# A change to a kernel

A Trainium2 kernel in raw Bass. Each change is traced through the code before it is run; then its result is given, and at the end why.

## The inputs

From the reference program:

~~~python
kernel_name = 'mk_macaron_d1_jaxref_r8_fdc081'
_drawn_inputs = setup_inputs
def setup_inputs(seed: int=0):
    np.random.seed(seed)
    _w = jnp.asarray
    def _L0_attn_setup():
        import jax, jax.numpy as jnp
        import numpy as np
        EMBED_DIM = 128
        NUM_HEADS = 16
        HEAD_DIM = EMBED_DIM // NUM_HEADS
        MASKED = True
        key = jax.random.key(seed)
        ks = jax.random.split(key, 9)
        B, S, E = (4, 256, EMBED_DIM)
        sc = 1.0 / np.sqrt(E)
        return {'x': jax.random.normal(ks[0], (B, S, E), jnp.float32), 'wq': jax.random.normal(ks[1], (E, E), jnp.float32) * sc, 'bq': jax.random.normal(ks[2], (E,), jnp.float32) * 0.02, 'wk': jax.random.normal(ks[3], (E, E), jnp.float32) * sc, 'bk': jax.random.normal(ks[4], (E,), jnp.float32) * 0.02, 'wv': jax.random.normal(ks[5], (E, E), jnp.float32) * sc, 'bv': jax.random.normal(ks[6], (E,), jnp.float32) * 0.02, 'wo': jax.random.normal(ks[7], (E, E), jnp.float32) * sc, 'bo': jax.random.normal(ks[8], (E,), jnp.float32) * 0.02}
    _L0_attn_in = _L0_attn_setup()
    def _L0_ffn_setup():
        import jax, jax.numpy as jnp
        import numpy as np
        N_EXP = 8
        TOP_K = 2
        CAPACITY_FACTOR = 1.25
        key = jax.random.key(seed)
        ks = jax.random.split(key, 5)
        B, T, D = (4, 128, 128)
        H = 4 * D
        E = N_EXP
        x = jax.random.normal(ks[0], (B, T, D), jnp.float32)
        gate_w = jax.random.normal(ks[1], (D, E), jnp.float32) * 0.02
        c_fc = jax.random.normal(ks[2], (E, D, H), jnp.float32) * 0.02
        fc_bias = jnp.zeros((E, 1, H), jnp.float32)
        c_proj = jax.random.normal(ks[3], (E, H, D), jnp.float32) * 0.02
        proj_bias = jnp.zeros((E, 1, D), jnp.float32)
        return dict(x=x, gate_w=gate_w, c_fc=c_fc, fc_bias=fc_bias, c_proj=c_proj, proj_bias=proj_bias)
    _L0_ffn_in = _L0_ffn_setup()
    _d = {'L0_attn_x': _L0_attn_in['x'], 'L0_attn_wq': _L0_attn_in['wq'], 'L0_attn_bq': _L0_attn_in['bq'], 'L0_attn_wk': _L0_attn_in['wk'], 'L0_attn_bk': _L0_attn_in['bk'], 'L0_attn_wv': _L0_attn_in['wv'], 'L0_attn_bv': _L0_attn_in['bv'], 'L0_attn_wo': _L0_attn_in['wo'], 'L0_attn_bo': _L0_attn_in['bo'], 'L0_ffn_gate_w': _L0_ffn_in['gate_w'], 'L0_ffn_c_fc': _L0_ffn_in['c_fc'], 'L0_ffn_fc_bias': _L0_ffn_in['fc_bias'], 'L0_ffn_c_proj': _L0_ffn_in['c_proj'], 'L0_ffn_proj_bias': _L0_ffn_in['proj_bias']}
    _x0 = _d['L0_attn_x']
    _d['L0_attn_x'] = jax.random.normal(jax.random.fold_in(jax.random.key(seed), 1), (4, 1024, 128), dtype=_x0.dtype)
    del _x0
    return _d
def setup_inputs(seed=0):
    import zlib
    import numpy as np
    out = dict(_drawn_inputs(seed))
    spreads = {'L0_ffn_fc_bias': (0.0, 0.452), 'L0_ffn_proj_bias': (0.0, 0.1)}
    factors = {'L0_attn_bq': 8.0, 'L0_attn_bk': 8.0, 'L0_attn_bo': 2.694}
    for name, (base, spread) in spreads.items():
        noise = np.random.default_rng([zlib.crc32(name.encode()), seed]).standard_normal(out[name].shape)
        drawn = base * np.exp(spread * noise) if base else spread * noise
        out[name] = jnp.asarray(drawn.astype(out[name].dtype))
    for name, factor in factors.items():
        out[name] = (out[name] * factor).astype(out[name].dtype)
    return out
~~~

## The kernel

This version passes the check below. Parts that the changes do not touch are left out, as marked.

~~~python
import concourse.bass as bass
from concourse import mybir
from contextlib import ExitStack
def macaron_block_kernel(nc, x, wq, bq, wk, bk, wv, bv, wo, bo, gate_w, c_fc, fc_bias, c_proj, proj_bias, out):
    f32, bf16, i32 = mybir.dt.float32, mybir.dt.bfloat16, mybir.dt.int32
    ALU, ACT, AX = mybir.AluOpType, mybir.ActivationFunctionType, mybir.AxisListType
    P = 128
    B, S, D = x.shape
    N = B * S
    E, _, F = c_fc.shape
    FB = F // P
    T = S // P
    NT = N // P
    NH, DH = 16, D // 16
    TOPK = 2
    CAP = int(1.25 * N * TOPK / E)
    CT = CAP // P
    EPS = 1e-5
    NEG = -3.0e38
    ROW = D + 4
    C_ID, C_P0, C_P1 = D, D + 1, D + 2
    SKIP = 1.0e6
    HS = 4
    NG = NH // HS
# ... lines 25 to 38 left out
    def unit_queries(u, last=False):
# ... lines 40 to 46 left out
    HB = T // 2
# ... lines 48 to 55 left out
        for _, segs, row, col in full:
            for pair in range(2):
                MUNITS.append((hf, pair, segs, row, col, False))
        for segs, row, col in ends:
# ... lines 60 to 116 left out
    TAIL = ["r_t0", ("ctx1", NG - 1), "r_lg0", "o_t1", "o_p1", "r_rk0", "r_t1", "r_lg1", "r_rk1"]
    TAIL_AT = len(PRO) + len(FIRST_USES) + (B - 2) * len(MID_USES) + len(LAST_USES)
    xf = x.rearrange("b s d -> (b s) d")
# ... lines 120 to 125 stand in the diff
    k_stack = nc.dram_tensor("k_stack", [B * NH * KS, S], bf16, kind="Internal").ap()
    max_rows = nc.dram_tensor("max_rows", [2 * 3 * HS, HALF], bf16, kind="Internal").ap()
    whole = ExitStack()
    with whole:
# ... lines 130 to 133 left out
        def sem(name):
            return whole.enter_context(nc.semaphore(name))
# ... lines 136 to 140 left out
        before = sb("before", [P, P], bf16)
        onesb = sb("onesb", [P, P], bf16)
        zero = sb("zero", [P, CT * ROW])
# ... lines 144 to 148 left out
        slot_of = sb("slot_of", [P, CT])
# ... lines 150 to 155 left out
        is_first = sb("is_first", [P, E, CT])
# ... lines 157 to 179 left out
        xT = sb("xT", [P, S])
# ... lines 181 to 194 left out
        row_ix = [sb("row_ix", [P, TOPK, T], i32)]
        scattered = [sem("scattered")]
        rows_free = sem("rows_free")
# ... lines 198 to 203 stand in the diff
        def wait_apart(eng, s, n):
            wait(eng, s, n)
            if not isinstance(n, int):
                eng.sem_inc(passed, 1)
        def pairs(eng, count, body):
            body(0, 0)
            body(0, 1)
            if count > 1:
                with eng.Fori(1, count) as h:
                    body(h, 0)
                    body(h, 1)
# ... lines 215 to 279 left out
        def router_second(step):
# ... lines 281 to 290 left out
            nc.vector.tensor_tensor(gap[:], top[:, :, 1], top[:, :, 0], ALU.subtract).then_inc(r_hot, 1)
# ... lines 292 to 330 left out
        def router_scatter(pool, buf, n):
            k, t = divmod(n, T)
            nc.gpsimd.indirect_dma_start(bucket[:, :], bass.IndirectOffsetOnAxis(ap=row_ix[buf][:, k, t:t + 1], axis=0),
                                         rows[buf][:, t, :], None, bounds_check=E * 4 * CAP - 1,
                                         oob_is_err=False).then_inc(scattered[buf], 16)
        WINDOW_STEPS = 3
        def router_windows(dve, s, at):
            nc.vector.tensor_scalar(seconds[:], taken[:, 1, :], float(CAP), None, ALU.min)
            nc.vector.tensor_scalar(firsts[:], taken[:, 0, :], float(CAP), None, ALU.min).then_inc(s, 1)
            dve.wait_ge(s, at + 1)
            nc.vector.tensor_tensor(total[:], firsts[:], taken[:, 1, :], ALU.add)
            nc.vector.tensor_tensor(window[:], e_base[:], firsts[:], ALU.subtract)
            nc.vector.tensor_tensor(is_first[:], slot_of[:, None, :].broadcast_to([P, E, CT]),
                                    firsts[:, :, None].broadcast_to([P, E, CT]), ALU.is_lt).then_inc(s, 1)
            dve.wait_ge(s, at + 2)
            nc.vector.tensor_tensor(is_used[:], slot_of[:, None, :].broadcast_to([P, E, CT]),
                                    total[:, :, None].broadcast_to([P, E, CT]), ALU.is_lt).then_inc(s, 1)
        def row_of(table, e):
# ... lines 349 to 361 stand in the diff
                wfc = [sbe(f"wfc{tag}{i}", [P, F]) for i in range(2)]
                wpj = [sbe(f"wpj{tag}{i}", [P, FB, D]) for i in range(2)]
                bfc = [sbe(f"bfc{tag}{i}", [P, FB]) for i in range(2)]
                bpj = [sbe(f"bpj{tag}{i}", [P, D]) for i in range(2)]
                xbT = [sbe(f"xbT{tag}{i}", [P, CAP]) for i in range(2)]
                hT = [sbe(f"hT{tag}{i}", [P, FB, 512]) for i in range(2)]
                ys = [sbe(f"ys{tag}{i}", [P, CT, D]) for i in range(2)]
                pw = sbe(f"pw{tag}", [P, CT])
# ... lines 370 to 375 stand in the diff
                def _(sp):
                    def load_rows(e, q, at):
                        wait_apart(sp, t_full, NC * (e - 1))
                        wait_apart(sp, e_chain, EXPERT_STEPS * (e - 1))
                        sp.dma_start(xb[q][:], bucket[bass.ds(at, CAP), :].rearrange("(t p) c -> p t c", p=P)
                                     ).then_inc(rows_ld[q], 16)
                    def load_weights(e, q):
                        wait_apart(sp, y_done, NC * (e - 1))
                        sp.dma_start(wfc[q][:], c_fc.rearrange("e d f -> (e d) f")[bass.ds(e * D, D), :]
                                     ).then_inc(w_ld[q], 16)
                        sp.dma_start(wpj[q][:], c_proj.rearrange("e f d -> (e f) d")[bass.ds(e * F, F), :]
                                     .rearrange("(b p) d -> p b d", p=P)).then_inc(w_ld[q], 16)
                        sp.dma_start(bpj[q][:], proj_bias.rearrange("e o d -> (e o) d")[bass.ds(e, 1), :]
                                     .broadcast_to([P, D])).then_inc(w_ld[q], 16)
                    def load(h, q):
# ... lines 391 to 397 stand in the diff
                        t0, n = CHUNKS[g]
                        if g == 0:
                            pe.wait_ge(rows_ld[q], 16 * use + 16)
                        wait(pe, t_evac, NC * e + g - 1)
                        for t in range(n):
                            i = nc.tensor.transpose(t_bank[(g + NC * q) % 2][:, t * P:(t + 1) * P],
                                                    xb[q][:, t0 + t, 0:D], ident[:])
                        i.then_inc(t_full, 1)
                    def up(c, cc, q, e):
                        t0, n = CHUNKS[cc]
                        pe.wait_ge(t_evac, NC * e + cc + 1)
                        for b in range(FB):
                            wait(pe, h_done, FB * (c - 1) + b + 1)
                            nc.tensor.matmul(h_bank[b][:, 0:n * P], wfc[q][:, b * P:(b + 1) * P],
                                             xbT[q][:, t0 * P:(t0 + n) * P], start=True, stop=True).then_inc(h_full, 1)
                    def down(c, cc, q):
                        t0, n = CHUNKS[cc]
                        par = (cc + NC * q) % 2
                        pe.wait_ge(h_done, FB * (c + 1))
                        wait(pe, y_done, c - 1)
# ... lines 418 to 421 left out
                        i.then_inc(y_full, 1)
                    def expert(e, q, use, more):
# ... lines 424 to 428 left out
                        if more:
                            transposes(e + 1, 1 - q, use + q, 0)
                        up(c + 2, 2, q, e)
                        if more:
                            transposes(e + 1, 1 - q, use + q, 1)
                        down(c + 1, 1, q)
                        if more:
# ... lines 436 to 441 left out
                    with nc.tensor.Fori(1, E // 2 - 1) as h:
# ... lines 443 to 447 left out
                def _(act):
                    def gelus(h, q):
                        e = 2 * h + q
                        for cc, (t0, n) in enumerate(CHUNKS):
                            c = NC * e + cc
                            par = (cc + NC * q) % 2
                            if cc == 0:
                                act.wait_ge(e_chain, EXPERT_STEPS * e + 1)
                            wait(act, y_full, c - 1)
                            for b in range(FB):
                                act.wait_ge(h_full, FB * c + b + 1)
# ... lines 459 to 464 stand in the diff
                        t0, n = CHUNKS[g]
                        dve.wait_ge(t_full, NC * e + g + 1)
                        if g == 0:
# ... lines 468 to 486 stand in the diff
                        step.end()
                    def weighted(e, q, cc):
# ... lines 489 to 491 left out
                        dve.wait_ge(y_full, c + 1)
                        y = ys[q][:, t0:t0 + n, :]
                        nc.vector.tensor_tensor(y, y_bank[par][:, 0:n * P].rearrange("p (t d) -> p t d", d=D),
                                                bpj[q][:, None, :].broadcast_to([P, n, D]), ALU.add).then_inc(y_done, 1)
                        dve.wait_ge(y_done, c + 1)
# ... lines 497 to 503 stand in the diff
                            if more:
                                turned(e + 1, 1 - q, g)
# ... lines 506 to 510 left out
                    expert(1, 1, 0, True)
                    with nc.vector.Fori(1, E // 2 - 1) as h:
                        expert(2 * h, 0, h, True)
# ... lines 514 to 538 stand in the diff
                             "gap_ok", "exp_ok", "rk_full", "place_ok", "a_eq", "a_num", "b_hot", "table_full", "slot_ok",
                             "d_chain"))
        got = [[sem(f"got{i}{g}") for g in range(NC)] for i in range(2)]
        w1_ld = [sem(f"w1_ld{i}") for i in range(2)]
        y_st = [sem(f"y_st{i}") for i in range(2)]
        bucket_zero, xn_st = sem("bucket_zero"), sem("xn_st")
        gate_mm, gate_ok, s_edge = sem("gate_mm"), sem("gate_ok"), sem("s_edge")
        s_sel = sem("s_sel")
        tr_full, tr_evac, up_full, up_done, dn_full, dn_done, bias_ok = (
            sem(n) for n in ("tr_full", "tr_evac", "up_full", "up_done", "dn_full", "dn_done", "bias_ok"))
        with ExitStack() as part:
# ... lines 550 to 554 left out
            xT1 = [sb1(f"xT1{i}", [P, S]) for i in range(2)]
# ... lines 556 to 581 left out
            xe = [sb1(f"xe{i}", [P, CT, D]) for i in range(2)]
# ... lines 583 to 588 left out
            ye = [sb1(f"ye{i}", [P, CT, D]) for i in range(2)]
# ... lines 590 to 592 left out
            def x_bank(b, half):
                return bank[2 * (b % 2) + half]
            @block.sync
# ... lines 596 to 602 stand in the diff
                    sp.dma_start(w_up[q][:], c_fc[e]).then_inc(w1_ld[q], 16)
                    sp.dma_start(w_dn[q][:], c_proj[e].rearrange("(b p) d -> p b d", p=P)).then_inc(w1_ld[q], 16)
                    sp.dma_start(b_dn[q][:], proj_bias[e].broadcast_to([P, D])).then_inc(w1_ld[q], 16)
                load_weights(0)
                load_weights(1)
                for b in range(B):
                    sp.wait_ge(r_rows, b + 1)
                    sp.dma_start(xn_rows[b * S:(b + 1) * S, :].rearrange("(t p) d -> p t d", p=P), xrow[b][:]
                                 ).then_inc(xn_st, 16)
                sp.wait_ge(s_zero, 1)
                for e in range(E):
                    for side in range(2):
                        at = 4 * CAP * e + (1 + side) * CAP
                        sp.dma_start(bucket[at:at + CAP, :].rearrange("(p r) c -> p (r c)", p=P), zero[:]
# ... lines 617 to 628 left out
            def _(pool):
                nc.gpsimd.iota(iota_i[:, 0:CT], pattern=[[P, CT]], base=0, channel_multiplier=1)
# ... lines 631 to 673 left out
                for e in range(E):
                    q = e % 2
                    wait(pool, tr_full, NC * (e - 1))
                    if e > 0:
                        pool.wait_ge(up_full, FB * (NC * (e - 1) + (2 if e == 1 else 1)))
                    for g, (t0, n) in enumerate(CHUNKS):
                        for t in range(t0, t0 + n):
                            nc.gpsimd.indirect_dma_start(
                                xe[q][:, t, :], None, xn_rows[:, :],
                                bass.IndirectOffsetOnAxis(ap=slot_tok[:, e * CT + t:e * CT + t + 1], axis=0),
                                bounds_check=N - 1, oob_is_err=False).then_inc(got[q][g], 16)
# ... lines 685 to 688 left out
            def _(dve):
# ... lines 690 to 697 left out
                nc.vector.memset(half_neg[:], -0.5)
                nc.vector.memset(taken1[0][:], 0.0)
                nc.vector.memset(zero[:], 0.0).then_inc(s_zero, 1)
# ... lines 701 to 707 stand in the diff
                    dve.wait_ge(x_stat, 2 * b + 1)
                    for t in range(T):
                        i = nc.vector.bn_aggr(mv1[:, b * T + t, :], st1[:, b * T + t, :])
# ... lines 711 to 725 left out
                nc.vector.tensor_copy(slot_of[:], iota_i[:, 0:CT])
# ... lines 727 to 738 left out
                def choose(c):
# ... lines 740 to 756 left out
                    nc.vector.tensor_tensor(gap1[:, ts], top1[:, ts, 1], top1[:, ts, 0], ALU.subtract).then_inc(gap_ok, 1)
# ... lines 758 to 806 left out
                tab = [t[:, 0:2 * SLOTS].rearrange("p (w s) -> p w s", w=2) for t in tab_bank]
# ... lines 808 to 827 left out
                def turned(e, q, g):
                    t0, n = CHUNKS[g]
                    dve.wait_ge(tr_full, NC * e + g + 1)
                    if g == 0:
                        wait(dve, dn_full, NC * (e - 1))
                        wait(dve, up_done, FB * NC * (e - 1))
                        nc.vector.tensor_copy(b_up[q][:], bias_up[:, bass.ds(e * FB, FB)]).then_inc(bias_ok, 1)
                    nc.vector.tensor_copy(xeT[q][:, t0 * P:(t0 + n) * P],
                                          t_bank[(g + NC * q) % 2][:, 0:n * P]).then_inc(tr_evac, 1)
                def biased(e, q, use, cc):
# ... lines 838 to 840 left out
                    if cc == 0:
                        wait(dve, y_st[q], 16 * NC * use)
# ... lines 843 to 864 left out
            def _(act):
# ... lines 866 to 880 left out
                def turned1(b):
                    wait(act, lg_full, b - 1)
# ... lines 883 to 892 left out
                def numbers(c):
                    act.wait_ge(a_eq, c + 1)
                    for t in range(U):
                        i = nc.scalar.activation(a_tok[c][:, t, :, 1, :], a_one[c][:, t, :, :], ACT.Copy,
                                                 scale=float(c * U + t))
                    i.then_inc(a_num, 1)
                numbers(0)
                numbers(1)
# ... lines 901 to 903 left out
                def gelus(h, q):
                    e = 2 * h + q
                    for cc, (t0, n) in enumerate(CHUNKS):
# ... lines 907 to 910 left out
                        wait(act, dn_full, c - 1)
# ... lines 912 to 915 left out
                pairs(nc.scalar, E // 2, gelus)
            @block.tensor
            def _(pe):
# ... lines 919 to 925 stand in the diff
                            i = nc.tensor.transpose(x_bank(b, half)[:, t * P:(t + 1) * P], xin[b][:, 4 * half + t, :], ident[:])
                        i.then_inc(xt_full, 1)
# ... lines 928 to 947 left out
                def table(c):
# ... lines 949 to 975 left out
                def transposes(e, q, use, g):
                    t0, n = CHUNKS[g]
                    pe.wait_ge(got[q][g], 16 * n * use + 16 * n)
                    wait(pe, tr_evac, NC * e + g - 1)
# ... lines 980 to 983 left out
                def up(c, cc, q, e):
                    t0, n = CHUNKS[cc]
                    pe.wait_ge(tr_evac, NC * e + cc + 1)
                    for b in range(FB):
                        wait(pe, up_done, FB * (c - 1) + b + 1)
                        nc.tensor.matmul(h_bank[b][:, 0:n * P], w_up[q][:, b * P:(b + 1) * P],
                                         xeT[q][:, t0 * P:(t0 + n) * P], start=True, stop=True).then_inc(up_full, 1)
                def down(c, cc, q):
# ... lines 992 to 994 left out
                    wait(pe, dn_done, c - 1)
# ... lines 996 to 1000 left out
                def expert(e, q, use, more, first=False):
# ... lines 1002 to 1013 left out
                    if more:
# ... lines 1015 to 1021 left out
                with nc.tensor.Fori(1, E // 2 - 1) as h:
# ... lines 1023 to 1026 left out
        m_full, m_done, s_full, e_done, masked, pv_done, o_done, c_full, c_evac, parts_ok, v_copied = (
            sem(n) for n in ("m_full", "m_done", "s_full", "e_done", "masked", "pv_done", "o_done", "c_full", "c_evac",
                             "parts_ok", "v_copied"))
        qa_ld = [sem(f"qa_ld{i}") for i in range(2)]
        qb_ld = [sem(f"qb_ld{i}") for i in range(2)]
        kp_ld = [sem(f"kp_ld{i}") for i in range(NG)]
        max_ld = [[sem(f"max_ld{hf}{i}") for i in range(2)] for hf in range(2)]
        max_st, x1_ld, x2_ld, x2_st, x2_bias, stack_st = (
            sem(n) for n in ("max_st", "x1_ld", "x2_ld", "x2_st", "x2_bias", "stack_st"))
# ... lines 1036 to 1041 stand in the diff
        l_chain = [sem(f"l_chain{i}") for i in range(2)]
        f_chain, f_var, f_rstd, f_norm, q0_st, k0_st, st_full, st_evac = (
            sem(n) for n in ("f_chain", "f_var", "f_rstd", "f_norm", "q0_st", "k0_st", "st_full", "st_evac"))
        y_got = [sem(f"y_got{i}") for i in range(2)]
        y_scaled, y_first, x1_ok, x1_st, y_ix = (sem(n) for n in ("y_scaled", "y_first", "x1_ok", "x1_st", "y_ix"))
        with ExitStack() as part:
            sba = maker(part)
            qa = [sba(f"qa{i}", [P, HS // 2, S], bf16) for i in range(2)]
            qb = [sba(f"qb{i}", [P, HS // 2, S], bf16) for i in range(2)]
            kp = [sba(f"kp{i}", [P, HS // 2, S], bf16) for i in range(NG)]
# ... lines 1052 to 1054 left out
            o_sb = sba("o_sb", [P, S])
            ctx = sba("ctx", [P, T, D])
            ctxT = sba("ctxT", [P, S])
# ... lines 1058 to 1061 left out
            xnT = sba("xnT", [P, S])
            x2 = sba("x2", [P, T, D])
            parts = [[sba(f"{n}{j}", [P, S], bf16) for j in range(3)] for n in ("qp", "kq")]
# ... lines 1065 to 1112 left out
            def store_pieces(eng, which, h0, h1, done):
                stack, order = ((q_stack, Q_PART), (k_stack, K_PART))[which]
                for j in range(3):
                    eng.wait_ge((part_one, rest_ok, split_ok)[j], 3 + which)
                    for c in range(len(order)):
                        if order[c] == j:
                            dst = stack[0:NH * KS, :].rearrange("(h c d) n -> c h d n", h=NH, d=DH)[c]
                            eng.dma_start(dst[h0:h1], parts[which][j][h0 * DH:h1 * DH, :]).then_inc(done, 16)
            @block.sync
            def _(sp):
                def load_stack(dst, stack, b, g, done):
                    src = stack[bass.ds(b * NH * KS + g * HS * KS, HS * KS), :].rearrange("(i s r) n -> s r i n", s=2, r=KS)
                    for s in range(2):
                        sp.dma_start(dst(s), src[s]).then_inc(done, 16)
# ... lines 1127 to 1130 left out
                def step(bt, g):
                    b, at = bt.b, bt.at
                    n, p = NG * b + g, g % 2
                    more = not (bt.final and g == NG - 1)
                    if g == 0:
                        if not bt.final:
                            wait_apart(sp, n_done, b + 1)
                            wait_apart(sp, x1_st, 16 * (b + 1))
                            sp.dma_start(x1[:], xf[bass.ds((b + 1) * S, S), :].rearrange("(t p) d -> p t d", p=P)
                                         ).then_inc(x1_ld, 16)
                        if not bt.first:
                            wait_apart(sp, r_rows, B + b - 1)
                            sp.dma_start(x2[:], mid[bass.ds((b - 1) * S, S), :].rearrange("(t p) d -> p t d", p=P)
                                         ).then_inc(x2_ld, 16)
                    if more:
                        wait_apart(sp, s_full, NS * n)
                        nb, ng = (b, g + 1) if g < NG - 1 else (b + 1, 0)
                        load_q(qb[1 - p], nb, ng, qb_ld[1 - p])
                    move(at[("max0", g)], 1 if is_last(b, g) else 0, b, g, 2 * n + 1)
                    if g == 1 and not bt.first:
                        store_x2(at, b - 1)
                    if g == 2 and not bt.first:
                        wait_apart(sp, x2_st, 16 * b)
                    if g == 2 and not bt.final:
                        store_stacks(b + 1)
                    if not (bt.final and g >= 2):
                        nb, ng = (b, g + 2) if g < 2 else (b + 1, g - 2)
                        if g >= 2:
                            wait_apart(sp, stack_st, STORES * (b + 2))
                        load_q(qa[p], nb, ng, qa_ld[p])
# ... lines 1161 to 1166 stand in the diff
                def move(use, hf, b, g, k):
                    par = g % 2
                    wait_apart(sp, c_evac, use + 1)
# ... lines 1170 to 1177 left out
                def store_stacks(b):
                    wait_apart(sp, split_ok, 4 * (b + 1))
                    for stack, tiles, order in ((q_stack, parts[0], Q_PART), (k_stack, parts[1], K_PART)):
                        for c, j in enumerate(order):
                            dst = stack[bass.ds(b * NH * KS, NH * KS), :].rearrange("(h c d) n -> c h d n", h=NH, d=DH)[c]
# ... lines 1183 to 1189 stand in the diff
                sp.dma_start(x1[:], xf[0:S, :].rearrange("(t p) d -> p t d", p=P)).then_inc(x1_ld, 16)
                store_x1(0)
                store_pieces(sp, 0, 0, 2 * HS, q0_st)
# ... lines 1193 to 1201 left out
                sweep(nc.sync, step)
                b = B - 1
                wait_apart(sp, r_rows, B + b)
# ... lines 1205 to 1210 stand in the diff
                    (kind, k), same = slot_before(entry, more)
                    if not same and first:
                        pe.wait_ge(m_done, max(m for m in range(NM) if m % 3 == SLOT[entry]) + 1)
                    elif kind == "score":
                        wait(pe, e_done, NS * (n if same else n - 1) + k + 1)
                    else:
                        wait(pe, m_done, NM * (n + 1 if same else n) + k + 1)
                def score(par, g, n, u, pair):
                    last = n == NG * B - 1
                    hf, kb = units_of(last)[u]
                    q0, w = unit_queries(u, last)
# ... lines 1222 to 1251 left out
                def values(par, n, u):
                    last = n == NG * B - 1
# ... lines 1254 to 1256 left out
                    if u in (0, turn_at):
                        wait(pe, o_done, 2 * n + u // turn_at)
                        if u == 0:
                            pe.wait_ge(v_copied, n + 1)
                    if u in masked_of(last):
                        pe.wait_ge(masked, len(MASKED) * n + masked_of(last).index(u) + 1)
# ... lines 1263 to 1270 left out
                def bank_free(use):
                    wait(pe, c_evac, use)
# ... lines 1273 to 1326 left out
                def step(bt, g):
                    b, at = bt.b, bt.at
                    n, par = NG * b + g, g % 2
                    more = not (bt.final and g == NG - 1)
                    nb, ng = (b, g + 1) if g < NG - 1 else (b + 1, 0)
                    pe.wait_ge(qb_ld[par], LOADS * uses_of(b, g))
                    for u in range(NU):
                        if u in (0, second_from(is_last(b, g))):
                            pe.wait_ge(max_ld[units_of(is_last(b, g))[u][0]][par], 32 * uses_of(b, g))
                        first = bt.first and g == 0
                        m0, m1 = M_FROM[u], M_FROM[u + 1]
                        for pair in range(2):
                            slot_free(("score", 2 * u + pair), n, more, first)
                            score(par, g, n, u, pair)
                            if pair == 1:
                                if u >= LAG:
                                    values(par, n, u - LAG)
                                elif not first:
                                    values(1 - par, n - 1, NU - LAG + u)
                            if more and m0 + pair < m1:
                                slot_free(("max", m0 + pair), n, more, first)
                                maxima(ng, nb, m0 + pair, SLOT["max", m0 + pair])
                        if u == 1:
                            max_rows_of(at[("max0", g)], n, 1)
                        if u == 2 and ("ctx0", g - 1) in at:
                            context(at[("ctx0", g - 1)], n - 1, 0)
                        if g == 0 and not bt.first and 3 <= u <= 6:
                            out_task(at, ("o_t0", "o_t1", "o_p0", "o_p1")[u - 3], b - 1)
                        if g == 1 and not bt.final and 3 <= u <= 7:
                            norm_task(at, ("x_t0", "x_t1", "q0", "q1", "k0")[u - 3], b + 1)
                        if g == 2 and not bt.first and 3 <= u <= 5:
                            out_task(at, ("r_t0", "r_t1", "r_lg")[u - 3], b - 1)
                        if g == 3 and not bt.final and 3 <= u <= 4:
                            norm_task(at, ("v0", "v1")[u - 3], b + 1)
                        if u == U_MA and more:
                            max_rows_of(at[("max1", g + 1)], n + 1, 0)
                        if u == 9 and g == 1 and not bt.final:
                            norm_task(at, "k1", b + 1)
                        if u == 9 and g == 2 and not bt.first:
                            out_task(at, "r_rk", b - 1)
                        if u == NU - 1 and not is_last(b, g):
                            context(at[("ctx1", g)], n, 1)
                        if is_last(b, g) and u == 6:
                            context(at[("ctx0", g)], n, 0)
                        if is_last(b, g) and 7 <= u <= 8:
                            out_task({"o_t0": at["l_t0"], "o_p0": at["l_p0"]}, ("o_t0", "o_p0")[u - 7], b)
# ... lines 1373 to 1420 left out
                for m in range(NM):
                    wait(pe, m_done, m - 2)
# ... lines 1423 to 1445 left out
            def _(act):
# ... lines 1447 to 1449 left out
                def take_max(use, k, hf):
                    wait(act, max_st, 16 * k)
                    take(use, m_rows[hf][:], m_bank[0:MR, 0:P])
                def take_o(n, hf, read):
                    last = n == NG * B - 1
                    act.wait_ge(pv_done, NU * n + (second_from(last) if hf != last else NU))
                    wait(act, c_full, read)
                    nc.scalar.copy(o_sb[:, hf * HALF:(hf + 1) * HALF], o_bank).then_inc(o_done, 1)
                def first_part(use, b, which, half, src):
                    act.wait_ge(c_full, use + 1)
                    if half == 0:
                        wait(act, stack_st, STORES * b)
# ... lines 1462 to 1495 left out
                def step(bt, g):
                    b, at = bt.b, bt.at
                    n = NG * b + g
                    more = not (bt.final and g == NG - 1)
                    for u in range(NU):
                        q0, w = unit_queries(u, is_last(b, g))
                        for pair in range(2):
                            if pair == 0:
                                wait(act, pv_done, NU * n + u - PTS + 1)
                            act.wait_ge(s_full, NS * n + 2 * u + pair + 1)
                            nc.scalar.activation(pt[u % PTS][:, 2 * pair:2 * pair + 2, 0:w],
                                                 ring[SLOT["score", 2 * u + pair]][:, :, 0:w], ACT.Exp,
                                                 scale=SCALE).then_inc(e_done, 1)
                        if u == LAG - 1 and not (bt.first and g == 0):
                            take_o(n - 1, 0, at[("max0", g)])
                        if u == 1:
                            take_max(at[("max0", g)], 2 * n + 1, 1 if is_last(b, g) else 0)
                        if g == 0 and not bt.first and 3 <= u <= 4:
                            out_take(at, ("o_t0", "o_t1")[u - 3])
                        if g == 1 and not bt.final and 3 <= u <= 7:
                            norm_task(at, ("x_t0", "x_t1", "q0", "q1", "k0")[u - 3], b + 1)
                        if g == 1 and not bt.final and u in (6, 7, 8, 10):
                            k = (6, 7, 8, 10).index(u)
                            second_part(at[("q0", "q1", "k0", "k1")[k]], k // 2, k % 2, k % 2)
                        if g == 2 and not bt.first and 3 <= u <= 4:
                            out_take(at, ("r_t0", "r_t1")[u - 3])
                        if g == 0 and not bt.final and u >= 10:
                            norm(b + 1, (u - 10) * T // 2, (u - 9) * T // 2)
                        if g == 1 and not bt.first and 1 <= u <= 2:
                            norm_out(b - 1, (u - 1) * T // 2, u * T // 2)
                        if u == T + LAG - 1 and not is_last(b, g):
                            take_o(n, 1, at[("max0", g)] + 1)
                        if is_last(b, g) and u == T // 2 + LAG - 1:
                            take_o(n, 0, at[("ctx0", g - 1)] + 1)
                        if is_last(b, g) and u == 7:
                            out_take({"o_t0": at["l_t0"]}, "o_t0")
                        if u == U_MA and more:
                            take_max(at[("max1", g + 1)], 2 * n + 2, 0 if n + 1 == NG * B - 1 else 1)
                        if u == 9 and g == 1 and not bt.final:
                            norm_task(at, "k1", b + 1)
                        if u == 9 and g == 2 and not bt.first:
                            router_exp(act, b - 1)
# ... lines 1538 to 1565 left out
            def _(dve):
                def reduce(n, m, slot):
                    last = n == NG * B - 1
                    hf, pair, segs, row, col, diag = munits_of(last)[m]
# ... lines 1570 to 1578 left out
                    if m in (first_maxima(last) - 1, NM - 1):
                        wait(dve, parts_ok, 2 * n - hf)
# ... lines 1581 to 1641 left out
                def third_part(which, half):
                    s = slice(half * 512, half * 512 + 512)
                    dve.wait_ge(rest_ok, 2 * half + which + 1)
                    nc.vector.tensor_tensor(parts[which][2][:, s], rest[:, which, :], parts[which][1][:, s],
                                            ALU.subtract).then_inc(split_ok, 1)
                def remainder(use, b, which, half, src):
# ... lines 1648 to 1650 left out
                    wait(dve, split_ok, k - 1)
                    nc.vector.scalar_tensor_tensor(rest[:, slot, :], src, (bq_c, bk_c)[which][:],
                                                   parts[which][0][:, half * 512:half * 512 + 512],
                                                   ALU.add, ALU.subtract).then_inc(c_evac, 1)
# ... lines 1655 to 1683 left out
                def step(bt, g):
                    b, at = bt.b, bt.at
                    n = NG * b + g
                    more = not (bt.final and g == NG - 1)
# ... lines 1688 to 1757 left out
                def late_top2(half, step):
# ... lines 1759 to 1775 left out
                    nc.vector.tensor_tensor(gap[:, hs], top[:, hs, 1], top[:, hs, 0], ALU.subtract).then_inc(l_hot, 1)
# ... lines 1777 to 1853 left out
            def _(pool):
                PART_STEPS = 4
                def split_max(n, turn_no, k, used):
# ... lines 1857 to 1861 left out
                    def step(i):
                        c[0] += 1
                        i.then_inc(p_chain, 1)
                        wait_apart(pool, p_chain, base + c[0])
# ... lines 1866 to 1870 left out
                    nc.gpsimd.tensor_tensor(mp[:, 2], m_neg[:], mp[:, 1], ALU.subtract).then_inc(parts_ok, 1)
                def third_part(b, which, half):
# ... lines 1873 to 1875 left out
                    nc.gpsimd.tensor_tensor(parts[which][2][:, s], rest[:, half, :], parts[which][1][:, s],
                                            ALU.subtract).then_inc(split_ok, 1)
                def copy_v(b, g, n, ready):
# ... lines 1879 to 1881 left out
                    nc.gpsimd.tensor_copy(vs[g % 2][:, :, :, 0:DH + 1],
                                          v_all[:, bass.ds(b * T, T), g * HS:(g + 1) * HS, :]).then_inc(v_copied, 1)
# ... lines 1884 to 1893 left out
                def fetch(rows_of, first, t0, t1):
                    for t in range(t0, t1):
                        for k in range(TOPK):
                            nc.gpsimd.indirect_dma_start(
                                gy[:, t, k, :], None, y_slots[:, :],
                                bass.IndirectOffsetOnAxis(ap=rows_of[:, first + t, k:k + 1], axis=0),
                                bounds_check=E * CAP - 1, oob_is_err=False).then_inc(y_got[t // HB], 16)
# ... lines 1901 to 1913 left out
                def bias_x2(b):
                    wait_apart(pool, x2_ld, 16 * (b + 1))
                    nc.gpsimd.tensor_tensor(x2[:], x2[:], bo_r[:, None, :].broadcast_to([P, T, D]), ALU.add).then_inc(x2_bias, 1)
# ... lines 1917 to 1920 left out
                def late_scatter(half):
                    pool.wait_ge(l_idx, half + 1)
                    for k in range(TOPK):
                        for t in range(HB):
                            src = rows_l[:, t, :] if half == 0 else rows[0][:, HB + t, :]
                            nc.gpsimd.indirect_dma_start(
                                bucket[:, :], bass.IndirectOffsetOnAxis(ap=late_ix[half][:, k, t:t + 1], axis=0), src, None,
                                bounds_check=E * 4 * CAP - 1, oob_is_err=False).then_inc(scattered[0], 16)
                def step(bt, g):
                    b, at = bt.b, bt.at
                    n = NG * b + g
                    more = not (bt.final and g == NG - 1)
                    nb, ng = (b, g + 1) if g < NG - 1 else (b + 1, 0)
                    for u in range(NU):
# ... lines 1935 to 1948 left out
                        if not bt.final and (g, u) == (1, 1):
                            wait_apart(pool, x1_ok, 2 * (b + 2))
                            nc.gpsimd.tensor_copy(y_here[:], y_row[:, bass.ds((b + 2) * T, T), :]).then_inc(y_ix, 1)
# ... lines 1952 to 2019 left out
~~~

## The check

Each version is built for the chip and then run in the instruction-level simulator with its race detector on. The run must end, and the outputs must be finite and agree with the reference within bounds. A version can fail by a data race, a semaphore race, a deadlock, NaN or inf, wrong values, a read of memory that it has not written, or a refusal by the build. The simulator fills memory that was never written with NaN and refuses most reads of bytes that still belong to an earlier tile.

## Change 1, to the kernel above

~~~diff
--- before.py
+++ after.py
@@ -120,6 +120,8 @@
     bucket = nc.dram_tensor("bucket", [E * 4 * CAP, ROW], f32, kind="Internal").ap()
     mid = nc.dram_tensor("mid", [N, D], f32, kind="Internal").ap()
     xn_rows = nc.dram_tensor("xn_rows", [N, D], f32, kind="Internal").ap()
+    y_tab = nc.dram_tensor("y_tab", [TOPK * N, D], f32, kind="Internal").ap()
+    y_last = nc.dram_tensor("y_last", [N, D], f32, kind="Internal").ap()
     y_slots = nc.dram_tensor("y_slots", [E * CAP, D], f32, kind="Internal").ap()
     last = out.rearrange("b s d -> (b s) d")
     q_stack = nc.dram_tensor("q_stack", [B * NH * KS, S], bf16, kind="Internal").ap()
@@ -198,6 +200,7 @@
         r_stat, r_rstd, r_shift, r_rows, r_hot, r_exp, r_idx, r_chain = (
             sem(n) for n in ("r_stat", "r_rstd", "r_shift", "r_rows", "r_hot", "r_exp", "r_idx", "r_chain"))
         passed = sem("passed")
+        quarter_ld = [sem(f"quarter_ld{i}") for i in range(B)]
         def wait(eng, s, n):
             if not (isinstance(n, int) and n <= 0):
                 eng.wait_ge(s, n)
@@ -349,13 +352,17 @@
             return nc.sync.value_load(table[0:1, bass.ds(e, 1)], min_val=0, max_val=(4 * E - 1) * CAP)
         CHUNKS = [(0, 4), (4, 4), (8, CT - 8)]
         NC = len(CHUNKS)
-        EXPERT_STEPS = 7
+        EXPERT_STEPS = 8
+        def by_rows(table, at, piece):
+            return table[at:at + N, :].rearrange("(p n) d -> p n d", p=P)[:, piece * T:piece * T + T, :]
         def experts(tag, dest):
             rows_ld = [sem(f"rows_ld{tag}{i}") for i in range(2)]
             w_ld = [sem(f"w_ld{tag}{i}") for i in range(2)]
-            t_full, t_evac, h_full, h_done, y_full, y_done, y_ready, added, e_chain = (
-                sem(f"{n}{tag}") for n in ("t_full", "t_evac", "h_full", "h_done", "y_full", "y_done", "y_ready",
-                                           "added", "e_chain"))
+            t_full, t_evac, h_full, h_done, y_full, y_done, y_ready, e_chain = (
+                sem(f"{n}{tag}") for n in ("t_full", "t_evac", "h_full", "h_done", "y_full", "y_done", "y_ready", "e_chain"))
+            sent = [sem(f"sent{tag}{i}") for i in range(2)]
+            sent_last, acc_ld, sum_tab, sum_acc, sum_all, out_st = (
+                sem(f"{n}{tag}") for n in ("sent_last", "acc_ld", "sum_tab", "sum_acc", "sum_all", "out_st"))
             with ExitStack() as part:
                 sbe = maker(part)
                 xb = [sbe(f"xb{tag}{i}", [P, CT, ROW]) for i in range(2)]
@@ -370,6 +377,9 @@
                 pd = sbe(f"pd{tag}", [P, CT])
                 ti = sbe(f"ti{tag}", [P, CT])
                 ids = [sbe(f"ids{tag}{i}", [P, CT], i32) for i in range(2)]
+                acc = [sbe(f"acc{tag}{i}", [P, T, D]) for i in range(B)]
+                tab = [[sbe(f"tab{tag}{k}{i}", [P, T, D]) for i in range(B)] for k in range(TOPK)]
+                tab_l = [sbe(f"tab_l{tag}{i}", [P, T, D]) for i in range(B)]
                 block = part.enter_context(nc.Block())
                 t_bank, y_bank, h_bank = bank[0:2], bank[2:4], bank[4:8]
                 @block.sync
@@ -391,7 +401,21 @@
                         e = 2 * h + q
                         load_rows(e, q, row_of(window, e))
                         load_weights(e, q)
-                    pairs(nc.sync, E // 2, load)
+                    load(0, 0)
+                    load(0, 1)
+                    for i in range(B):
+                        sp.dma_start(acc[i][:], by_rows(mid, 0, i)).then_inc(acc_ld, 16)
+                    with nc.sync.Fori(1, E // 2) as h:
+                        load(h, 0)
+                        load(h, 1)
+                    sp.wait_ge(sent[0], 16 * CT * (E // 2))
+                    sp.wait_ge(sent[1], 16 * CT * (E // 2 - 1))
+                    for i in range(B):
+                        for k in range(TOPK):
+                            sp.dma_start(tab[k][i][:], by_rows(y_tab, k * N, i)).then_inc(quarter_ld[i], 16)
+                    sp.wait_ge(sent_last, 16 * CT)
+                    for i in range(B):
+                        sp.dma_start(tab_l[i][:], by_rows(y_last, 0, i)).then_inc(quarter_ld[i], 16)
                 @block.tensor
                 def _(pe):
                     def transposes(e, q, use, g):
@@ -459,6 +483,10 @@
                                 nc.scalar.activation(hT[par][:, b, 0:n * P], h_bank[b][:, 0:n * P], ACT.Gelu,
                                                      bias=bfc[q][:, b:b + 1]).then_inc(h_done, 1)
                     pairs(nc.scalar, E // 2, gelus)
+                    for i in range(B):
+                        act.wait_ge(sum_all, i + 1)
+                        act.dma_start(by_rows(dest, 0, i), acc[i][:]).then_inc(out_st, 16)
+                    act.wait_ge(out_st, 16 * B)
                 @block.vector
                 def _(dve):
                     def turned(e, q, g):
@@ -468,19 +496,21 @@
                             wait(dve, y_full, NC * (e - 1))
                         nc.vector.tensor_copy(xbT[q][:, t0 * P:(t0 + n) * P],
                                               t_bank[(g + NC * q) % 2][:, 0:n * P]).then_inc(t_evac, 1)
-                    def numbers(e, q, use):
+                    def numbers(e, q, use, last=False):
                         step = Steps(dve, e_chain, e * EXPERT_STEPS, EXPERT_STEPS)
                         wait(dve, h_done, FB * NC * (e - 1))
                         step(nc.vector.tensor_copy(bfc[q][:], bias_up[:, bass.ds(e * FB, FB)]))
                         dve.wait_ge(rows_ld[q], 16 * use + 16)
-                        wait(dve, added, 16 * CT * (e - 1))
+                        wait(dve, sent[q], 16 * CT * use)
                         one, used = is_first[:, bass.ds(e, 1), :], is_used[:, bass.ds(e, 1), :]
                         one = one.rearrange("p o t -> p (o t)")
                         used = used.rearrange("p o t -> p (o t)")
-                        nc.vector.tensor_scalar(ti[:], xb[q][:, :, C_ID], SKIP, None, ALU.subtract)
+                        on = 0.0 if last else float(N)
+                        nc.vector.tensor_scalar(ti[:], xb[q][:, :, C_ID], SKIP - on, None, ALU.subtract)
                         step(nc.vector.tensor_tensor(pd[:], xb[q][:, :, C_P0], xb[q][:, :, C_P1], ALU.subtract))
                         step(nc.vector.tensor_tensor(pd[:], pd[:], one, ALU.mult))
                         step(nc.vector.tensor_tensor(pd[:], pd[:], xb[q][:, :, C_P1], ALU.add))
+                        step(nc.vector.scalar_tensor_tensor(ti[:], one, -on, ti[:], ALU.mult, ALU.add))
                         step(nc.vector.tensor_tensor(ti[:], ti[:], used, ALU.mult))
                         step(nc.vector.scalar_tensor_tensor(pw[:], pd[:], 0.5, used, ALU.mult, ALU.mult))
                         step(nc.vector.tensor_scalar(ids[q][:], ti[:], SKIP, None, ALU.add))
@@ -497,7 +527,7 @@
                         nc.vector.tensor_tensor(y, y, pw[:, t0:t0 + n, None].broadcast_to([P, n, D]),
                                                 ALU.mult).then_inc(y_ready, 1)
                     def expert(e, q, use, more):
-                        numbers(e, q, use)
+                        numbers(e, q, use, not more)
                         dve.wait_ge(w_ld[q], 48 * use + 48)
                         weighted(e, q, 0)
                         for g in range(NC):
@@ -514,25 +544,41 @@
                         expert(2 * h + 1, 1, h, True)
                     expert(E - 2, 0, E // 2 - 1, True)
                     expert(E - 1, 1, E // 2 - 1, False)
+                    for i in range(B):
+                        dve.wait_ge(quarter_ld[i], 16 * (1 + TOPK))
+                        nc.vector.tensor_tensor(tab[0][i][:], tab[0][i][:], tab[1][i][:], ALU.add).then_inc(sum_tab, 1)
+                    dve.wait_ge(acc_ld, 16 * B)
+                    for i in range(B):
+                        dve.wait_ge(sum_tab, i + 1)
+                        nc.vector.tensor_tensor(acc[i][:], acc[i][:], tab[0][i][:], ALU.add).then_inc(sum_acc, 1)
+                    for i in range(B):
+                        dve.wait_ge(quarter_ld[i], 16 * (2 + TOPK))
+                        dve.wait_ge(sum_acc, i + 1)
+                        nc.vector.tensor_tensor(acc[i][:], acc[i][:], tab_l[i][:], ALU.add).then_inc(sum_all, 1)
                 @block.gpsimd
                 def _(pool):
-                    def send(h, q):
-                        e = 2 * h + q
-                        wait_apart(pool, added, e * CT * 16)
+                    def send(e, q, table, rows_of, done):
                         for cc, (t0, n) in enumerate(CHUNKS):
                             wait_apart(pool, y_ready, NC * e + cc + 1)
                             for t in range(t0, t0 + n):
                                 nc.gpsimd.indirect_dma_start(
-                                    dest, bass.IndirectOffsetOnAxis(ap=ids[q][:, t:t + 1], axis=0), ys[q][:, t, :],
-                                    None, bounds_check=N - 1, oob_is_err=False, compute_op=ALU.add).then_inc(added, 16)
-                    pairs(nc.gpsimd, E // 2, send)
-                    wait_apart(pool, added, E * CT * 16)
+                                    table[:, :], bass.IndirectOffsetOnAxis(ap=ids[q][:, t:t + 1], axis=0), ys[q][:, t, :],
+                                    None, bounds_check=rows_of - 1, oob_is_err=False).then_inc(done, 16)
+                    send(0, 0, y_tab, TOPK * N, sent[0])
+                    send(1, 1, y_tab, TOPK * N, sent[1])
+                    with nc.gpsimd.Fori(1, E // 2 - 1) as h:
+                        send(2 * h, 0, y_tab, TOPK * N, sent[0])
+                        send(2 * h + 1, 1, y_tab, TOPK * N, sent[1])
+                    send(E - 2, 0, y_tab, TOPK * N, sent[0])
+                    send(E - 1, 1, y_last, N, sent_last)
+                    pool.wait_ge(sent[0], 16 * CT * (E // 2))
+                    pool.wait_ge(sent[1], 16 * CT * (E // 2 - 1))
+                    pool.wait_ge(sent_last, 16 * CT)
         U = NT // 2
         SLOTS = E * CT
         W = TOPK * E
         s_w, s_gate, s_zero = (sem(n) for n in ("s_w", "s_gate", "s_zero"))
         s_iota, s_const, s_cdve, s_wt = (sem(n) for n in ("s_iota", "s_const", "s_cdve", "s_wt"))
-        x_ld = [sem(f"x_ld{i}") for i in range(B)]
         (x_stat, x_mom, x_pow, x_rstd, xt_full, xt_evac, lg_full, lg_done, hot_ok, gap_ok, exp_ok, rk_full, place_ok,
          a_eq, a_num, b_hot, table_full, slot_ok, d_chain) = (
             sem(n) for n in ("x_stat", "x_mom", "x_pow", "x_rstd", "xt_full", "xt_evac", "lg_full", "lg_done", "hot_ok",
@@ -596,7 +642,7 @@
             def _(sp):
                 for b in range(B):
                     sp.dma_start(xin[b][:], xf[b * S:(b + 1) * S, :].rearrange("(t p) d -> p t d", p=P)
-                                 ).then_inc(x_ld[b], 16)
+                                 ).then_inc(quarter_ld[b], 16)
                 def load_weights(e):
                     q = e % 2
                     wait(sp, dn_done, NC * (e - 1))
@@ -701,7 +747,7 @@
                 dve.wait_ge(s_const, 1)
                 nc.vector.tensor_scalar(centre[:], ident[:], -1.0 / D, None, ALU.add).then_inc(gate_ok, 1)
                 def stats(b):
-                    dve.wait_ge(x_ld[b], 16)
+                    dve.wait_ge(quarter_ld[b], 16)
                     for t in range(T):
                         i = nc.vector.bn_stats(st1[:, b * T + t, :], xin[b][:, t, :])
                     i.then_inc(x_stat, 1)
@@ -919,7 +965,7 @@
                 pe.wait_ge(s_const, 3)
                 pe.wait_ge(s_gate, 16)
                 def turn1(b):
-                    pe.wait_ge(x_ld[b], 16)
+                    pe.wait_ge(quarter_ld[b], 16)
                     wait(pe, xt_evac, 2 * (b - 1))
                     for half in range(2):
                         for t in range(4):
@@ -1036,6 +1082,7 @@
         n_stat, n_rstd, n_done, n_chain, part_one, rest_ok, split_ok, cleared, p_chain, v_ones, ctx_chain, win2 = (
             sem(n) for n in ("n_stat", "n_rstd", "n_done", "n_chain", "part_one", "rest_ok", "split_ok", "cleared",
                              "p_chain", "v_ones", "ctx_chain", "win2"))
+        tab_zero = sem("tab_zero")
         half_ok, r_num, n_pow = (sem(n) for n in ("half_ok", "r_num", "n_pow"))
         l_mom, l_var, l_rstd, l_rows, l_hot, l_exp, l_idx = (
             sem(n) for n in ("l_mom", "l_var", "l_rstd", "l_rows", "l_hot", "l_exp", "l_idx"))
@@ -1161,6 +1208,10 @@
                         load_k(nb, ng)
                     if g == 0 and not bt.final:
                         store_x1(b + 1)
+                    if g == 0:
+                        for table, row in ((y_tab, 0), (y_tab, N), (y_last, 0)):
+                            sp.dma_start(by_rows(table, row, b), zero[:, 0:T * D].rearrange("p (t d) -> p t d", d=D)
+                                         ).then_inc(tab_zero, 16)
                     if more:
                         nb, ng = (b, g + 1) if g < NG - 1 else (b + 1, 0)
                         move(at[("max1", g + 1)], 0 if is_last(nb, ng) else 1, nb, ng, 2 * n + 2)
@@ -1183,7 +1234,7 @@
                             sp.dma_start(dst, tiles[j][:]).then_inc(stack_st, 16)
                 def store_x2(at, b):
                     wait_apart(sp, c_evac, at["o_p1"] + 1)
-                    sp.dma_start(last[bass.ds(b * S, S), :].rearrange("(t p) d -> p t d", p=P), x2[:]).then_inc(x2_st, 16)
+                    sp.dma_start(mid[bass.ds(b * S, S), :].rearrange("(t p) d -> p t d", p=P), x2[:]).then_inc(x2_st, 16)
                 def store_x1(b):
                     wait_apart(sp, x1_ok, 2 * (b + 1))
                     sp.dma_start(mid[bass.ds(b * S, S), :].rearrange("(t p) d -> p t d", p=P), x1[:]).then_inc(x1_st, 16)
@@ -1205,6 +1256,7 @@
                 sp.dma_start(x2[:], mid[b * S:(b + 1) * S, :].rearrange("(t p) d -> p t d", p=P)).then_inc(x2_ld, 16)
                 store_x2(tail_at, b)
                 wait_apart(sp, x2_st, 16 * B)
+                sp.wait_ge(tab_zero, 16 * 3 * B)
             @block.tensor
             def _(pe):
                 def slot_free(entry, n, more, first):
~~~

### Trace

1. The diff in order.
 - New DRAM tables: `y_tab` [8192, 128] and `y_last` [4096, 128].
 - `quarter_ld[0..3]` is created in the outer scope. It later replaces `x_ld` in the first part.
 - `EXPERT_STEPS` goes from 7 to 8, and `by_rows` is added.
 - `added` is replaced by `sent[0..1]` and `sent_last`. New semaphores are `acc_ld`, `sum_tab`, `sum_acc`, `sum_all`, `out_st`.
 - New SBUF tiles `acc`, `tab`, `tab_l`, each [P, 8, 128].
 - sync loads `acc`, `tab`, `tab_l`; the scalar queue stores `acc` to `dest`.
 - `numbers` changes its index arithmetic and its wait; the vector engine sums the tables at the end.
 - gpsimd scatters plainly into the tables instead of accumulating into `dest`.
 - The attention part clears the tables under `tab_zero`, and `store_x2` writes `mid` instead of `last`.

2. Sizes: N=4096, T=8, E=8, CAP = int(1.25*4096*2/8) = 1280, CT=10, ROW=132, NC=3. The source `zero[:, 0:T * D]` takes 1024 of 1320 columns, so it is inside the tile. The new tiles cost 16 of 4 KiB, or 64 KiB per partition. The total for this scope cannot be formed from the printed lines. The visible expert tiles are about 56 KiB, so nothing points at the 208 KiB limit.

3. Step count: `numbers` calls `step` on bfc, pd, pd, pd, the new ti, ti times used, pw and ids. That is 8, which equals `EXPERT_STEPS`. The scalar wait `EXPERT_STEPS * e + 1` still means the bfc copy of expert e, and it scales with the constant.

4. Are the indices right? For e<7, ti = id - (1000000 - 4096) = id - 995904. Where `one` is 1, the new step subtracts 4096. After the `used` product and adding SKIP, a first choice lands on id, a second on id+4096, and an unused slot on 1000000, which the bound 8191 skips. All values are integers below 2^24. For e=7, `on` is 0.0, so the index is id with bound 4095. Two experts give a token one row in each half of `y_tab`, except what expert 7 writes to `y_last`; the sum of three tables plus `mid` is right. Rows nobody scatters to must be zero, which step 5 covers.

5. Are the tables cleared first? `by_rows(table, row, b)` for b=0..3 covers rows p*32 + 8b .. +7 in three tables: 12 DMAs. `sp.wait_ge(tab_zero, 16 * 3 * B)` asks 192, the full count, at the end of the sync stream of that block, before the experts. Source `zero` was memset in the first part. In the middle sweep b may be a loop value, and the slice `piece * T:piece * T + T` is then an expression, where other lines use `bass.ds`. Whether the builder takes this is not shown, so no verdict rests on it.

6. Do scatters and buffer reuse line up? For e=2, q=0, use=1, the wait is `sent[0]` >= 160. Only expert 0's ten scatters can have contributed, because expert 2's depend on `y_ready` that comes later. For e=7, use=3, `sent[1]` >= 480 counts experts 1, 3 and 5, and expert 7 increments `sent_last`. `ids[q]` and `ys[q]` are rewritten only after that wait. These are full counts, so partial DMA increments do no harm.

7. Does sync deadlock? All loads through e=7 are issued before `sp.wait_ge(sent[0], 640)` and `sent[1]` >= 480. Those counts come from experts 0..6, which need nothing later from sync. `sent_last` >= 160 needs expert 7, whose rows and weights are already requested. The `acc` load has 4 DMAs and waits 64. No cycle appears.

8. Now the shared `quarter_ld[i]`. In the first part, one x load adds 16, waited by vector and tensor at 16; no other increment comes before that block ends. Value on entry to the experts: 16. Then sync issues, per i:
 - `sp.dma_start(tab[k][i][:], by_rows(y_tab, k * N, i)).then_inc(quarter_ld[i], 16)` for k=0,1, which brings 32 and 48;
 - after `sp.wait_ge(sent_last, 16 * CT)`, `sp.dma_start(tab_l[i][:], ...).then_inc(quarter_ld[i], 16)`, which brings 64.
 The vector engine waits `quarter_ld[i], 16 * (1 + TOPK)` = 48 before reading `tab[0][i]` and `tab[1][i]`, then 64 before `tab_l[i]`.

9. Can 48 be met by other than x, tab0 and tab1? This needs the `tab_l` load in flight while a `tab` load is unfinished. Between the two groups sync waits only `sent_last`, which counts gpsimd scatters of expert 7. Those depend on `y_ready` from the vector engine, not on the `tab` loads landing. The vector engine's last `y_ready` also precedes its wait for 48, so `sent_last` can fill without that wait passing. Example for i=3: the eight `tab` loads are issued after `sent[0]`, `sent[1]`. If `sent_last` is already 160, `tab_l` loads follow at once. The Trainium skill's DMA page says data descriptors on a queue carry no completion order and nothing orders DMAs across engines. It warns that two DMAs in flight on one semaphore can fill a count before the earlier has landed. So 16 + 16 (tab0) + 16 from a mix of tab1 and `tab_l` can reach 48 with part of `tab[1][3]` not landed.

10. Does some other wait order it? `acc_ld` and `sum_tab` come after the 48 wait. There is no wait on `quarter_ld` in the sync stream. The gate at 64 is a full total and is sound; the one at 48 is not. Sync queue order does not help, by the same page. The wait at 48 is therefore open on the printed code.

11. The remaining sums: `sum_tab` i+1, `sum_acc` i+1 and `sum_all` i+1 count vector instructions in order, each incremented once per i. The `acc[i]` store waits `sum_all`, and `out_st` is waited at 64. `store_x2` writes back the same `mid` rows that `x2_ld` had read, and `x2_st` is waited at 64 before the block ends; the `acc` load follows in a later block.

12. Weighing: index, step and buffer counts close. The fault left is the 48 wait on `quarter_ld`, which increments from the `tab_l` load can meet without ordering. A race detector judges by order rather than by timing, so the run is expected to stop on this as a semaphore race, with the data race on `tab[1]` as its consequence. A build refusal of the slice in step 5 is a lesser possibility.

Verdict before the run: it fails with a semaphore race (chance of passing: 14 in 100).

### Result

The version failed with a semaphore race.

~~~text
SemaphoreRace: SP (I-11724) increments semaphore 111:quarter_ld0 from 48 to 64 and is not ordered after DVE (I-12941)'s wait for it >= 48, which can be met by SP (I-11715) (incremented it to 32), SP (I-11716) (incremented it to 48) and also by SP (I-11716) (incremented it to 48) and this update: on hardware the wait may pass after either.
~~~

## Trying a fix

Step 9 found it, for every `quarter_ld[i]`: SP (I-11724), 48 to 64, is the `tab_l` load; SP (I-11715) and (I-11716), to 32 and 48, are the `tab` loads; DVE (I-12941) waits for 48. The `tab_l` increment must be ordered after both `tab` increments.

~~~diff
--- before.py
+++ after.py
@@ -416,4 +416,5 @@
                     sp.wait_ge(sent_last, 16 * CT)
                     for i in range(B):
+                        sp.wait_ge(quarter_ld[i], 16 * (1 + TOPK))
                         sp.dma_start(tab_l[i][:], by_rows(y_last, 0, i)).then_inc(quarter_ld[i], 16)
                 @block.tensor
~~~

SP now sees 16 from x and 32 from the two `tab` loads before it issues `tab_l[i]`, so the last 16 cannot help the vector wait for 48. All `tab` loads are issued earlier, so SP cannot deadlock there, and the total stays 64. No semaphore or SBUF is added. A second fault hidden by the first message, perhaps in the table scatters or clears, remains the main risk, a modest one. Chance of passing: 85 in 100.

The patched version passed the check.

The run confirms that no fault is left that the check sees; the patched version was not run on a chip. The patch cures the fault: only the x load and the two `tab` loads of an i can bring the vector engine's wait to 48. It gives up the overlap of each `tab_l[i]` load with the `tab` loads of the same i. A separate semaphore for each `tab_l[i]`, waited at 16 before the last sum of that i, would keep that overlap, if the kernel has four more semaphores to spare.

## Why change 1 failed

For a wait for at least a count, an increment that the wait did not count is safe when it is ordered after the wait, or after the increments that the wait counted. The `tab_l` load was ordered after neither. The rule is the one the message applies, and the Trainium skill's DMA page gives its ground: two DMAs in flight on one semaphore can fill each other's count. Before the change each x semaphore took one increment of 16 and was waited at that full total, and these table loads did not exist. On a chip, `tab[0][0]` or `tab[1][0]` could be read partly stale, so a chip can be harmed; not run there.

The trace in hindsight. Steps 8 to 10 decided it, and they hold: the shared semaphore, the count 16+16+16 and the missing order between `sent_last` and the wait at 48. The message's second way of meeting the wait leaves out the load of `tab[0][0]`, where steps 9 and 12 name only `tab[1]`. Step 5 left open whether the builder takes a plain slice where b may be a loop value. The patched version builds and passes with `by_rows(table, row, b)`, so the builder takes this call, though that does not show that it takes a plain slice of a loop value; the unsummed space in step 2 is settled. The left-out lines of `down` and `weighted` were not needed.

To carry over. When a wait asks for less than a semaphore's final total, check that every increment it does not count is ordered after the increments it counts, or after the wait itself, not merely after some other work is done. For a DMA load, that order must hold before the load is issued.
